# A change to a kernel

A Trainium2 kernel in raw Bass. Each change is traced through the code before it is run; then its result is given, and at the end why.

## The inputs

From the reference program:

~~~python
kernel_name = 'mk_flamingo_gated_d2_seqx_r8_daa9d4'
~~~

The reference program's inputs, by name, type and shape:

~~~text
x: float32 [16, 64, 256]
ctx_2048: float32 [16, 64, 256]
g_xattn: float32 [2]
g_ffn: float32 [2]
L0_xattn_ln_w: float32 [256]
L0_xattn_ln_b: float32 [256]
L0_xattn_wq: float32 [2048, 256]
L0_xattn_wq_scale: float32 []
L0_xattn_q_in_scale: float32 [256]
L0_xattn_wqx: float32 [2048, 256]
L0_xattn_wqx_scale: float32 []
L0_xattn_qx_in_scale: float32 [256]
L0_xattn_wk: float32 [1024, 256]
L0_xattn_wk_scale: float32 []
L0_xattn_k_in_scale: float32 [256]
L0_xattn_wv: float32 [1024, 256]
L0_xattn_wv_scale: float32 []
L0_xattn_v_in_scale: float32 [256]
L0_xattn_w_kv_x: float32 [2048, 256]
L0_xattn_qln_w: float32 [128]
L0_xattn_qln_b: float32 [128]
L0_xattn_kln_w: float32 [128]
L0_xattn_kln_b: float32 [128]
L0_xattn_qxln_w: float32 [128]
L0_xattn_qxln_b: float32 [128]
L0_xattn_kxln_w: float32 [128]
L0_xattn_kxln_b: float32 [128]
L0_xattn_wproj: float32 [256, 4096]
L0_xattn_proj_w_scale: float32 []
L0_xattn_proj_in_scale: float32 []
L0_xattn_proj_smooth: float32 [4096]
L0_ffn_router_w: float32 [32, 256]
L0_ffn_w_gate: float32 [32, 256, 96]
L0_ffn_w_up: float32 [32, 256, 96]
L0_ffn_w_down: float32 [32, 96, 256]
L1_xattn_gamma: float32 []
L1_ffn_gate_W_packed: int32 [2048, 128]
L1_ffn_gate_scales: float32 [2048, 8]
L1_ffn_up_W_packed: int32 [2048, 128]
L1_ffn_up_scales: float32 [2048, 8]
L1_ffn_down_W_packed: int32 [256, 1024]
L1_ffn_down_scales: float32 [256, 64]
~~~

## The kernel

This version passes the check below. Parts that the changes do not touch are left out, as marked.

~~~python
from contextlib import ExitStack
import numpy as np
import concourse.bass as bass
from concourse import mybir
ALU = mybir.AluOpType
ACT = mybir.ActivationFunctionType
AX = mybir.AxisListType
F32 = mybir.dt.float32
F32R = mybir.dt.float32r
BF16 = mybir.dt.bfloat16
U16 = mybir.dt.uint16
FP8 = mybir.dt.float8e4
I32 = mybir.dt.int32
P = 128
BATCH, SEQ, HID = 16, 64, 256
TOKENS = BATCH * SEQ
TILES = TOKENS // P
CH = HID // P
HEADS, GROUPS, HD = 16, 8, 128
HPG = HEADS // GROUPS
EPS = 1e-5
FP8_MAX = 448.0
V_LNW, V_LNB, V_IN, V_HLN, V_SMOOTH, V_SCALAR = 0, 2, 4, 12, 20, 52
S_WQ, S_WQX, S_WK, S_WV, S_PW, S_PI, S_GX0, S_GX1, S_GF0, S_GF1, S_GAMMA = range(V_SCALAR, V_SCALAR + 11)
N_VEC = V_SCALAR + 11
EXPERTS, EXPERT_ROWS = 32, 96
# ... lines 27 to 30 left out
def keep_busy(nc, k, bank, count):
    for _ in range(count):
        nc.tensor.matmul(k.ps[:, bank, :].rearrange("p (r n) -> p r n", r=4), k.ident[:],
                         k.ident[:].unsqueeze(1).broadcast_to([P, 4, P]), start=True, stop=True)
# ... lines 35 to 43 left out
def row_rstd(nc, pool, mv, rstd, half_neg, stats_in, s0, chain, c0, halves=(0, 1), twice=False):
    for f in halves:
        cols = slice(4 * f, 4 * f + 4)
        pool.wait_ge(stats_in, s0 + 8 * f + 8)
        nc.gpsimd.tensor_scalar(rstd[:, cols], mv[:, cols, 1], *((1.0 + EPS, EPS * EPS) if twice else (1.0, EPS)), ALU.mult, ALU.add
                                ).then_inc(chain, 1)
        pool.wait_ge(chain, c0 + 2 * f + 1)
        nc.gpsimd.tensor_tensor(rstd[:, cols], rstd[:, cols], half_neg[:, cols], ALU.pow).then_inc(chain, 1)
def row_scale(nc, dve, x, h, mv, rstd, rstd_in, d0, done, halves=(0, 1)):
    for n in range(4 * halves[0], 4 * halves[-1] + 4):
        if n % 4 == 0:
            dve.wait_ge(rstd_in, d0 + 2 * (n // 4) + 2)
        nc.vector.tensor_scalar(h[:, n, :], x[:, n, :], mv[:, n, 0:1], rstd[:, n:n + 1],
                                ALU.subtract, ALU.mult).then_inc(done, 1)
def round_to_fp8(nc, chain, y, e, out):
    chain(nc.vector.tensor_scalar(y, y, -FP8_MAX, FP8_MAX, ALU.max, ALU.min))
    chain(nc.vector.tensor_scalar(e.bitcast(U16), y.bitcast(U16), 0x7F80, None, ALU.bitwise_and))
    chain(nc.vector.tensor_scalar(e, e, 2.0 ** -6, 24.0, ALU.max, ALU.mult))
    chain(nc.vector.tensor_tensor(y, y, e, ALU.add))
    chain(nc.vector.tensor_tensor(out, y, e, ALU.subtract))
def gated_attention(nc, k, a):
    x, ident, vec, ps = k.x, k.ident, k.vec, k.ps
    with ExitStack() as st:
        sb = lambda name, shape, dt: st.enter_context(nc.sbuf_tensor(name, shape, dt))
        sem = lambda name: st.enter_context(nc.semaphore(name))
        ctx_in = sb("ctx_in", [P, CH, TOKENS], F32)
        h_rows = sb("h_rows", [P, TILES, HID], F32)
        stats = sb("stats", [P, TILES, 6], F32)
        mv = sb("mv", [P, TILES, 2], F32)
        row_std = sb("row_std", [P, TILES], F32)
# ... lines 74 to 77 left out
        xq = sb("xq", [P, 4, CH, TOKENS], F32R)
# ... lines 79 to 83 left out
        CENTRED = 6
        w_in = sb("w_in", [P, CH, NB * P], F32)
        w_mean = sb("w_mean", [P, CH, CENTRED], F32)
        wp_in = sb("wp_in", [P, 2 * HPG, HID], F32)
        wt_hi = sb("wt_hi", [P, 2, CH, NB * P], F32R)
        wt_lo = sb("wt_lo", [P, 2, CH, NB * P], F32R)
        wp_hi = sb("wp_hi", [P, 2 * HPG, HID], F32R)
        wp_lo = sb("wp_lo", [P, 2 * HPG, HID], F32R)
        qT = sb("qT", [P, 2, BATCH, HPG, SEQ], F32)
        kT = sb("kT", [P, 2, TOKENS], F32)
        v_rows = sb("v_rows", [P, 3, 4, 2 * HD], F32)
        qn = sb("qn", [P, 2, 6, HD], F32)
        square = sb("square", [P, 2, 6, HD], BF16)
        sumsq = sb("sumsq", [P, 2, 6], F32)
        rstd = sb("rstd6", [P, 2, 6], F32)
        mx = sb("mx", [P, 2, 8], F32)
        total = sb("total", [P, 2, 8], F32)
        probs = sb("probs", [P, 2, 8, SEQ], F32)
        pT = sb("pT", [P, 4, P], F32)
        y16 = scaled16[:].rearrange("p r c k n -> p r (c k n)")[:, :, 0:HPG * 512].rearrange("p r (h n) -> p r h n", h=HPG)
# ... lines 104 to 124 stand in the diff
                if g > 0:
                    sp.wait_ge(s["wt_lo_done"], CH * g)
                sp.dma_start(w_in[:], a["wt"][g]).then_inc(s["w_in"], 16)
            def load_output_weights(g):
                if g > 0:
                    sp.wait_ge(s["wp_lo_done"], g)
                sp.dma_start(wp_in[:], a["wp"][g]).then_inc(s["wp_in"], 16)
# ... lines 132 to 138 left out
            for g in range(1, GROUPS):
# ... lines 140 to 142 left out
        def _(pe):
            mm = nc.tensor.matmul
            def project(h, i):
                n, par = 4 * h + i, h // 2 % 2
                first, tokens = PROJ + 2 * (i % 2), slice((4 * (h % 2) + i) * P, (4 * (h % 2) + i) * P + P)
# ... lines 148 to 155 left out
                for bank, col, width, kind, wcol in ((0, 0, 256, 0, 0), (0, 256, 256, 1, 256), (1, 0, 128, 2, 512),
# ... lines 157 to 159 left out
                    else:
                        terms = [(xq[:, kind], wt_hi[:, par]), (xq[:, kind], wt_lo[:, par])]
                    steps = [(c, l, w) for c in range(CH) for l, w in terms]
                    for j, (c, left, w) in enumerate(steps):
                        last = mm(ps[:, first + bank, col:col + width], left[:, c, tokens], w[:, c, wcol:wcol + width],
                                  start=(j == 0), stop=(j == len(steps) - 1))
                last.then_inc(s["proj_ready"], 1)
            def turn_tile(h, i):
                n, bank = 4 * h + i, PROJ + 2 * (i % 2)
# ... lines 169 to 175 left out
            def scores(u, r):
                if 2 * u + r == 0:
                    pe.wait_ge(s["affine_done"], 4 * CH)
                if r == 0:
                    pe.wait_ge(s["tq_copied"], 2 * u + 2)
                    pe.wait_ge(s["tk_copied"], 4 * u + 4)
                if 2 * u + r > 0:
                    pe.wait_ge(s["shifted"], 2 * u + r)
                for b in range(8):
                    batch = 8 * (u % 2) + b
                    for head in range(HPG):
                        last = mm(ps[SEQ * head:SEQ * head + SEQ, S_BANK, b * SEQ:b * SEQ + SEQ], qT[:, r, batch, head, :],
                                  kT[:, r, batch * SEQ:batch * SEQ + SEQ], start=True, stop=True)
                last.then_inc(s["scores_ready"], 1)
            def turn_probs(u, r):
                pe.wait_ge(s["probs_ready"], 2 * u + r + 1)
                if 2 * u + r > 0:
                    pe.wait_ge(s["pt_copied"], 2 * u + r)
                for pair in range(4):
                    last = nc.tensor.transpose(ps[:, PT_BANK, pair * P:pair * P + P],
                                               probs[:, r, 2 * pair:2 * pair + 2, :].rearrange("p b t -> p (b t)"), ident[:])
                last.then_inc(s["pt_ready"], 1)
            def values(u, r):
# ... lines 199 to 213 stand in the diff
            def outputs(u):
                pe.wait_ge(s["catq_ready"], 2 * u + 2)
                pe.wait_ge(s["wp_lo_done"], u // 2 + 1)
                for j in range(2):
                    for q in range(2):
# ... lines 219 to 228 stand in the diff
                    project(h, 0)
                    project(h, 1)
                if is_unit(h - 2):
                    turn_probs(h - 2, 1)
                if is_unit(h - 1):
                    scores(h - 1, 0)
                if here:
                    turn_tile(h, 0)
                if is_unit(h - 2):
                    values(h - 2, 1)
                if is_unit(h - 1):
                    scores(h - 1, 1)
# ... lines 241 to 244 left out
                if is_unit(h - 1):
                    turn_probs(h - 1, 0)
                if is_unit(h - 2):
                    outputs(h - 2)
# ... lines 249 to 251 left out
                if is_unit(h - 1):
                    values(h - 1, 0)
            pe.wait_ge(s["ident_in"], 16)
            for q in range(4):
                pe.wait_ge(s["row_normed"], 2 * q + 2)
                for c in range(CH):
                    for t in range(2):
                        last = nc.tensor.transpose(ps[:, ROW_BANKS[q], c * 256 + t * P:c * 256 + t * P + P],
# ... lines 260 to 268 stand in the diff
                act.wait_ge(s["wt_centred"], CH * g + c + 1)
                for cols, kind in W_BLOCKS:
                    scale = 1.0 if kind is None else w_scale[:, CH * kind + c:CH * kind + c + 1]
                    last = nc.scalar.activation(wt_hi[:, g % 2, c, cols], w_in[:, c, cols], ACT.Copy, scale=scale)
                last.then_inc(s["wt_hi_done"], 1)
            def output_weights_high(g):
                act.wait_ge(s["wp_in"], 16 * g + 16)
                if g > 0:
                    act.wait_ge(s["out_ready"], 4 * g)
                nc.scalar.copy(wp_hi[:].rearrange("p f o -> p (f o)"), wp_in[:].rearrange("p f o -> p (f o)")
                               ).then_inc(s["wp_hi_done"], 1)
            def squares(h, i):
# ... lines 281 to 285 left out
                for j in range(6):
                    bank = PROJ + 2 * (i % 2) + j // 4
                    last = nc.scalar.activation(square[:, i % 2, j, :], ps[:, bank, (j % 4) * P:(j % 4) * P + P], ACT.Square,
                                                scale=float(HD) ** -0.5, accum_out=sumsq[:, i % 2, j:j + 1])
                last.then_inc(s["sq_done"], 1)
            def copy_values(h, i):
                if h >= 3:
                    act.wait_ge(s["pv_ready"], 4 * (h - 3) + 4)
                nc.scalar.copy(v_rows[:, h % 3, i, :], ps[:, PROJ + 2 * (i % 2) + 1, 256:512]).then_inc(s["v_copied"], 1)
            def keys(h, i):
                t = 4 * (h % 2) + i
                act.wait_ge(s["tk_ready"], 4 * h + i + 1)
                if i % 2:
                    for r in range(2):
                        nc.scalar.activation(qT[:, r, 2 * t:2 * t + 2].rearrange("p b h s -> p h b s"),
                                             ps[:, PROJ + 2, 256 * r:256 * r + 256].rearrange("p (h b s) -> p h b s", h=HPG, b=2),
                                             ACT.Identity, bias=vec[:, V_HLN + 2 * r + 1:V_HLN + 2 * r + 2],
                                             scale=vec[:, V_HLN + 2 * r:V_HLN + 2 * r + 1])
                for r in range(2):
                    last = nc.scalar.activation(kT[:, r, t * P:t * P + P], ps[:, PROJ + 2 * (i % 2) + 1, r * P:r * P + P],
                                                ACT.Identity, bias=vec[:, V_HLN + 5 + 2 * r:V_HLN + 6 + 2 * r],
                                                scale=vec[:, V_HLN + 4 + 2 * r:V_HLN + 5 + 2 * r])
                last.then_inc(s["tk_copied"], 1)
            def take(u, r):
                if u > 0:
                    act.wait_ge(s["catq_ready"], 2 * (u - 1) + r + 1)
# ... lines 312 to 318 stand in the diff
                    last.then_inc(s[f"cat_taken{r}"], 1)
            def exponent(u, r):
                act.wait_ge(s["shifted"], 2 * u + r + 1)
                nc.scalar.activation(probs[:, r], probs[:, r], ACT.Exp, scale=float(HD) ** -0.5).then_inc(s["exp_done"], 1)
            def probs_out(u, r):
                act.wait_ge(s["pt_ready"], 2 * u + r + 1)
                if 2 * u + r > 0:
                    act.wait_ge(s["pv_ready"], 4 * u + 2 * r)
                nc.scalar.copy(pT[:].rearrange("p q m -> p (q m)"), ps[:, PT_BANK, :]).then_inc(s["pt_copied"], 1)
            def step(h):
                g, here = h // 2, is_unit(h)
# ... lines 330 to 334 left out
                if is_unit(h - 2):
                    probs_out(h - 2, 1)
                if here:
                    keys(h, 0)
                if is_unit(h - 1):
                    exponent(h - 1, 0)
                if is_unit(h - 2):
                    take(h - 2, 1)
                if here:
                    keys(h, 1)
                if h % 2 == 1 and g + 1 < GROUPS:
                    weights_high(g + 1, 1)
                if h % 2 == 0 and h > 0 and g + 1 < GROUPS:
# ... lines 348 to 355 left out
                if is_unit(h - 1):
                    probs_out(h - 1, 0)
                    exponent(h - 1, 1)
# ... lines 359 to 363 left out
                if h % 2 == 1 and g < GROUPS:
                    output_weights_high(g)
                if is_unit(h - 1):
                    take(h - 1, 0)
            act.dma_start(vec[:], a["vec"]).then_inc(s["v_in"], 16)
            act.wait_ge(s["v_in"], 16)
            nc.scalar.activation(k.gain[:, :], vec[:, S_GX0:S_GF1 + 1], ACT.Tanh)
# ... lines 371 to 374 left out
            def scale_rows(q):
# ... lines 376 to 378 left out
                for c in range(CH):
                    nc.scalar.activation(lnT[:, c * 256:c * 256 + 256], ps[:, ROW_BANKS[q], c * 256:c * 256 + 256], ACT.Identity,
                                         bias=vec[:, V_LNB + c:V_LNB + c + 1], scale=vec[:, V_LNW + c:V_LNW + c + 1]
                                         ).then_inc(s["affine_done"], 1)
                if q >= 2:
                    act.wait_ge(s["quantised"], q - 1)
                for c in range(CH):
                    act.wait_ge(s["affine_done"], CH * q + c + 1)
# ... lines 387 to 399 stand in the diff
            nc.gpsimd.memset(k.half_neg[:], -0.5).then_inc(s["row_std_done"], 1)
            pool.wait_ge(s["row_std_done"], 1)
            row_rstd(nc, pool, mv, row_std, k.half_neg, s["stats_done"], 0, s["row_std_done"], 1, twice=True)
            nc.gpsimd.memset(acc[:], 0.0).then_inc(s["acc_zeroed"], 1)
            def rstd_of(h, i):
                n = 4 * h + i
# ... lines 406 to 408 left out
                nc.gpsimd.tensor_tensor(rstd[:, i % 2, :], sumsq[:, i % 2, :], k.eps[:, 0:6], ALU.add
# ... lines 410 to 413 left out
            def normalise_probs(u, r):
                pool.wait_ge(s["rtotal_done"], 2 * u + r + 1)
                nc.gpsimd.tensor_tensor(probs[:, r], probs[:, r], total[:, r, :].unsqueeze(2).broadcast_to([P, 8, SEQ]),
                                        ALU.mult).then_inc(s["probs_ready"], 1)
            def step(h):
                g, here = h // 2, is_unit(h)
                if here:
                    rstd_of(h, 0)
                    rstd_of(h, 1)
                if is_unit(h - 1):
                    normalise_probs(h - 1, 0)
                if here:
                    rstd_of(h, 2)
# ... lines 427 to 434 stand in the diff
                n = [0]
                def chain(ins):
                    n[0] += 1
                    if n[0] == 5:
                        ins.then_inc(s["quantised"], 1)
                    else:
# ... lines 441 to 445 left out
                round_to_fp8(nc, chain, scaled16[:, j % 2], power16[:], xq[:, :, :, j * 256:j * 256 + 256].rearrange("p k c n -> p c k n"))
            def sum_weights(g, c):
                if c == 0:
                    dve.wait_ge(s["w_in"], 16 * g + 16)
                nc.vector.tensor_reduce(w_mean[:, c, :], w_in[:, c, 0:CENTRED * P].rearrange("p (b d) -> p b d", b=CENTRED),
                                        AX.X, ALU.add).then_inc(s["wt_summed"], 1)
            def centre_weights(g, c):
                dve.wait_ge(s["wt_summed"], CH * g + c + 1)
                rows = w_in[:, c, 0:CENTRED * P].rearrange("p (b d) -> p b d", b=CENTRED)
                nc.vector.scalar_tensor_tensor(rows, w_mean[:, c, :].unsqueeze(2).broadcast_to([P, CENTRED, HD]), -1.0 / HD, rows,
                                               ALU.mult, ALU.add).then_inc(s["wt_centred"], 1)
            def weights_low(g, c):
                dve.wait_ge(s["wt_hi_done"], CH * g + c + 1)
                for cols, kind in W_BLOCKS:
                    low, high = wt_lo[:, g % 2, c, cols], wt_hi[:, g % 2, c, cols].bitcast(F32)
                    if kind is None:
                        last = nc.vector.tensor_tensor(low, w_in[:, c, cols], high, ALU.subtract)
                    else:
                        last = nc.vector.scalar_tensor_tensor(low, w_in[:, c, cols], w_scale[:, CH * kind + c:CH * kind + c + 1], high,
                                                              ALU.mult, ALU.subtract)
                last.then_inc(s["wt_lo_done"], 1)
            def output_weights_low(g):
                dve.wait_ge(s["wp_hi_done"], g + 1)
                nc.vector.tensor_tensor(wp_lo[:].rearrange("p f o -> p (f o)"), wp_in[:].rearrange("p f o -> p (f o)"),
                                        wp_hi[:].rearrange("p f o -> p (f o)").bitcast(F32), ALU.subtract).then_inc(s["wp_lo_done"], 1)
            def normalise(h, i):
                n, bank = 4 * h + i, PROJ + 2 * (i % 2)
# ... lines 473 to 475 left out
                nc.vector.tensor_tensor(qn[:, i % 2, 0:4, :], ps[:, bank, :].rearrange("p (h d) -> p h d", h=4),
                                        rstd[:, i % 2, 0:4].unsqueeze(2).broadcast_to([P, 4, HD]), ALU.mult)
                dve.wait_ge(s["v_copied"], n + 1)
                nc.vector.tensor_tensor(qn[:, i % 2, 4:6, :], ps[:, bank + 1, 0:256].rearrange("p (h d) -> p h d", h=2),
                                        rstd[:, i % 2, 4:6].unsqueeze(2).broadcast_to([P, 2, HD]), ALU.mult
                                        ).then_inc(s["normed"], 1)
            def queries(h, i):
                t = 4 * (h % 2) + i
                dve.wait_ge(s["tq_ready"], 4 * h + i + 1)
                for r in range(2):
                    last = nc.vector.tensor_scalar(qT[:, r, 2 * t:2 * t + 2].rearrange("p b h s -> p h b s"),
                                                   ps[:, PROJ + 2 * (i % 2), 256 * r:256 * r + 256].rearrange("p (h b s) -> p h b s", h=HPG, b=2),
                                                   vec[:, V_HLN + 2 * r:V_HLN + 2 * r + 1],
                                                   vec[:, V_HLN + 2 * r + 1:V_HLN + 2 * r + 2], ALU.mult, ALU.add)
                last.then_inc(s["tq_copied"], 1)
            def shift(u, r):
                dve.wait_ge(s["scores_ready"], 2 * u + r + 1)
                scores = ps[:, S_BANK, :].rearrange("p (b t) -> p b t", b=8)
                nc.vector.tensor_reduce(mx[:, r, :], scores, AX.X, ALU.max).then_inc(s["max_done"], 1)
                dve.wait_ge(s["max_done"], 2 * u + r + 1)
                if u > 0:
                    dve.wait_ge(s["pt_ready"], 2 * u + r - 1)
                nc.vector.tensor_tensor(probs[:, r], scores, mx[:, r, :].unsqueeze(2).broadcast_to([P, 8, SEQ]),
                                        ALU.subtract).then_inc(s["shifted"], 1)
            def totals(u, r):
                dve.wait_ge(s["exp_done"], 2 * u + r + 1)
                nc.vector.tensor_reduce(total[:, r, :], probs[:, r], AX.X, ALU.add).then_inc(s["total_done"], 1)
                dve.wait_ge(s["total_done"], 2 * u + r + 1)
# ... lines 504 to 510 stand in the diff
                    steps[0] += 1
                    if steps[0] == 5:
                        ins.then_inc(s["catq_ready"], 1)
# ... lines 514 to 525 stand in the diff
                if here:
                    normalise(h, 0)
                if is_unit(h - 1):
                    shift(h - 1, 0)
                if here:
                    normalise(h, 1)
                    queries(h, 0)
                if is_unit(h - 1):
                    totals(h - 1, 0)
# ... lines 535 to 542 left out
                if is_unit(h - 2):
                    quantise(h - 2, 1)
                if is_unit(h - 1):
                    shift(h - 1, 1)
                if here:
                    normalise(h, 2)
                if is_unit(h - 2):
                    add_outputs(h - 2, 0)
                if here:
                    normalise(h, 3)
                if is_unit(h - 2):
                    add_outputs(h - 2, 1)
                if here:
                    queries(h, 2)
                if ahead and h % 2 == 1:
# ... lines 558 to 570 stand in the diff
            nc.vector.reciprocal(r_in[:], vec[:, V_IN:V_IN + 8]).then_inc(s["params_ready"], 1)
            nc.vector.reciprocal(r_smooth[:], vec[:, V_SMOOTH:V_SMOOTH + 2 * HEADS].rearrange("p (a h) -> p a h", a=2)
                                 ).then_inc(s["params_ready"], 1)
            for t in range(4):
                nc.vector.tensor_scalar(w_scale[:, CH * t:CH * t + CH], vec[:, V_IN + CH * t:V_IN + CH * t + CH],
                                        vec[:, S_WQ + t:S_WQ + t + 1], None, ALU.mult).then_inc(s["params_ready"], 1)
# ... lines 577 to 580 left out
            quantise_rows(0)
            for c in range(CH):
                weights_low(0, c)
            for c in range(CH):
                dve.wait_ge(s["c_high"], c + 1)
                nc.vector.tensor_tensor(ctx_lo[:, c, :], ctx_in[:, c, :], ctx_hi[:, c, :].bitcast(F32), ALU.subtract
# ... lines 587 to 600 stand in the diff
        sem = lambda n: st.enter_context(nc.semaphore(name + n))
        self.nc, self.k, self.interleaved = nc, k, interleaved
        self.h = sb("h", [P, TILES, HID], F32)
        self.stats = sb("stats", [P, TILES, 6], F32)
        self.mv = sb("mv", [P, TILES, 2], F32)
        self.rstd = sb("rstd", [P, TILES], F32)
# ... lines 607 to 614 left out
    def vector_low(self, dve):
        nc, k = self.nc, self.k
        for j in range(2 * CH):
# ... lines 618 to 620 left out
            nc.vector.tensor_tensor(k.hT_lo[:, c, cols], k.ps[:, j, :], k.hT_hi[:, c, cols].bitcast(F32), ALU.subtract
                                    ).then_inc(self.low, 1)
    def tensor(self, pe):
        nc, k = self.nc, self.k
        for j in range(2 * CH):
            half, c = divmod(j, CH)
            if self.interleaved and j == CH:
                keep_busy(nc, k, 7, 2)
            pe.wait_ge(self.normed, 4 * half + 4)
            for t in range(4):
                rows = self.h[:, half * 4 + t, :]
                src = rows.rearrange("p (j c) -> p c j", c=CH)[:, c, :] if self.interleaved else rows[:, c * P:c * P + P]
                last = nc.tensor.transpose(k.ps[:, j, t * P:t * P + P], src, k.ident[:])
# ... lines 634 to 640 left out
C_HEADS, C_DIM, C_PARTS = 8, 8, 4
C_ROWS = C_DIM * C_PARTS
C_GROUP = P // C_ROWS
class Context:
    def __init__(self, nc, k, a, st):
        sb = lambda n, shape, dt: st.enter_context(nc.sbuf_tensor("context_" + n, shape, dt))
        self.nc, self.k, self.a = nc, k, a
        self.rows = sb("rows", [P, TILES, HID], F32)
# ... lines 649 to 654 left out
        self.mx = sb("mx", [P, CH, P], F32)
# ... lines 656 to 659 left out
    def sync(self, sp):
        a = self.a
        sp.dma_start(self.rows[:], a["ctx"].rearrange("b s d -> (b s) d").rearrange("(n p) d -> p n d", p=P)).then_inc(self.rows_in, 16)
# ... lines 663 to 676 left out
    def gpsimd(self, pool):
# ... lines 678 to 681 left out
        for par in range(2):
            for head in range(C_HEADS):
                col = 2 * C_DIM + head // 2 % 2
                nc.gpsimd.memset(self.vmask[:, par, :, head, col:col + 1], 1.0)
def split_high(copy, split, rows, first, last, done):
    for par in range(2):
        dst = split[0:64].rearrange("p (n b) f -> p n b f", b=2)[:, first:last, par]
        copy(dst, rows[64 * par:64 * par + 64, first:last]).then_inc(done, 1)
# ... lines 690 to 695 left out
class Router:
    def __init__(self, nc, k, a, st):
        sb = lambda n, shape, dt: st.enter_context(nc.sbuf_tensor("route_" + n, shape, dt))
# ... lines 699 to 707 left out
        self.col = sb("col", [P, TILES], F32)
# ... lines 709 to 714 left out
    def tensor_logits(self, pe):
        nc, k, E = self.nc, self.k, EXPERTS
        pe.wait_ge(self.split, 2)
        for n in range(TILES):
            steps = [(c, l, w) for c in range(CH) for l, w in ((k.hT_hi, self.r_hi), (k.hT_hi, self.r_lo), (k.hT_lo, self.r_hi))]
# ... lines 720 to 730 left out
    def scalar_exponent(self, act):
        act.wait_ge(self.shifted, 1)
# ... lines 733 to 736 left out
    def vector_split(self, dve):
# ... lines 738 to 742 left out
        nc.vector.tensor_tensor(self.r_lo[:], self.r_rows[:], self.r_hi[:].bitcast(F32), ALU.subtract).then_inc(self.split, 1)
    def vector_choose(self, dve):
        nc, probs, rest, top, col, parts, step = self.nc, self.probs, self.rest, self.top, self.col, self.parts, self.chain_step
# ... lines 746 to 748 left out
        def chain(ins):
# ... lines 750 to 754 left out
        nc.vector.tensor_tensor(probs[:], logits, over(col[:]), ALU.subtract).then_inc(self.shifted, 1)
# ... lines 756 to 777 left out
class FourBitWeights:
    WALL = 6 * 2 * P
    def __init__(self, nc, k, a, st):
        sb = lambda n, shape, dt: st.enter_context(nc.sbuf_tensor("ffn_" + n, shape, dt))
# ... lines 782 to 790 left out
        self.values = sb("values", [P, 3, HID], U16)
# ... lines 792 to 799 left out
    def unpack(self, dve, j, b, part, free):
        nc, s, n = self.nc, self.s, [0]
        def chain(ins):
# ... lines 803 to 822 left out
    def vector_stats_ahead(self, dve, x_done):
        dve.wait_ge(x_done, TILES // 2)
# ... lines 825 to 840 left out
def gated_mlp(nc, k, a, name, moe, gain):
    NBLK = 3 if moe else 2
    STEPS = 8
    WG, WD = NBLK * P, NBLK * HID
    WALL = 2 * CH * WG + WD
    ps, x, ident = k.ps, k.x, k.ident
    func = ACT.Silu if moe else ACT.Gelu_apprx_tanh
    G_BANK, U_BANK, R_BANK, OUT = 0, 1, 2, 4
    with ExitStack() as st:
        sb = lambda n, shape, dt: st.enter_context(nc.sbuf_tensor(name + n, shape, dt))
# ... lines 851 to 872 left out
        def _(sp):
# ... lines 874 to 891 left out
            if not moe:
# ... lines 893 to 896 left out
                sp.wait_ge(s["stored"], 16 * (TILES // 2))
# ... lines 898 to 918 left out
        def _(pe):
            mm = nc.tensor.matmul
# ... lines 921 to 925 left out
            def half_block(j, b, blk, half, first=False):
# ... lines 927 to 930 left out
                for sem_free, sem_ready, bank, base in (("act_done", "g_ready", G_BANK, 0), (used, "u_ready", U_BANK, CH * WG)):
                    if not first:
                        pe.wait_ge(s[sem_free], v)
                    steps = [(c, w, h) for c in range(CH) for w, h in ((w_hi, k.hT_hi), (w_lo, k.hT_hi), (w_hi, k.hT_lo))]
                    for n, (c, w, h) in enumerate(steps):
                        col = base + c * WG + blk * P
# ... lines 937 to 949 left out
            def down(j, b, blk, half):
                v = 2 * NBLK * (2 * j + b) + 2 * blk + half
                pe.wait_ge(s["in_lo_done"], v + 1)
                for o in range(CH):
                    for w, h in ((w_hi, in_hi), (w_lo, in_hi), (w_hi, in_lo)):
                        col = 2 * CH * WG + blk * HID + o * P
# ... lines 956 to 958 left out
            def steps(j, first):
# ... lines 960 to 985 left out
        def _(act):
# ... lines 987 to 1006 left out
            def steps(j, first):
# ... lines 1008 to 1041 left out
        def _(dve):
            def unit(j, b, blk, half, first):
# ... lines 1044 to 1048 left out
                if moe:
                    nc.vector.tensor_tensor(act_g[:, half, :], act_g[:, half, :], ps[:, U_BANK, :], ALU.mult).then_inc(s["gated"], 1)
                    dve.wait_ge(s["gated"], v + 1)
                    dve.wait_ge(s["r_ready"], v + 1)
                    nc.vector.tensor_tensor(inner[:, half, :], act_g[:, half, :], ps[:, R_BANK, :], ALU.mult).then_inc(s["inner_done"], 1)
                else:
                    nc.vector.tensor_tensor(inner[:, half, :], act_g[:, half, :], ps[:, U_BANK, :], ALU.mult).then_inc(s["inner_done"], 1)
# ... lines 1056 to 1058 left out
            def steps(j, first):
# ... lines 1060 to 1084 left out
            for q in range(TILES // 2):
                dve.wait_ge(s["turned"], q + 1)
                rows = x[:, 2 * q:2 * q + 2, :].rearrange("p t o -> p (t o)")
# ... lines 1088 to 1093 left out
        sb = lambda n, shape, dt: st.enter_context(nc.sbuf_tensor("moe_" + n, shape, dt))
# ... lines 1095 to 1100 left out
        sb = lambda n, shape, dt: st.enter_context(nc.sbuf_tensor("ffn_" + n, shape, dt))
# ... lines 1102 to 1106 left out
def channel_attention(nc, k, a):
    x, ident, vec, ps = k.x, k.ident, k.vec, k.ps
    k.late_stack = ExitStack()
    k.ffn = FourBitWeights(nc, k, a, k.late_stack)
    with ExitStack() as st:
        sb = lambda name, shape, dt: st.enter_context(nc.sbuf_tensor("ca_" + name, shape, dt))
        sem = lambda name: st.enter_context(nc.semaphore("ca_" + name))
        gain = sb("gain", [P, 1], F32)
# ... lines 1115 to 1120 left out
        spread, minus, mx, vmask = k.context.spread, k.context.minus, k.context.mx, k.context.vmask
# ... lines 1122 to 1156 left out
        def _(pe):
            mm = nc.tensor.matmul
# ... lines 1159 to 1170 left out
            def row_scores(b, pair):
                n = a_use(b, pair)
                if pair % 2 == 0:
                    pe.wait_ge(s["b_taken"], b_use["rows", b, pair // 2] + 1)
                if n >= 2:
                    pe.wait_ge(s["a_taken"], n - 1)
                for qt in range(CH):
                    for e in range(2):
                        group, rows = cut(2 * pair + e)
                        last = mm(ps[:, A_BANK + 2 * (n % 2) + e, qt * HID:qt * HID + HID], qk_rows[rows, b % 3, group, 0, qt * P:qt * P + P],
                                  qk_rows[rows, b % 3, group, 1, :], start=True, stop=True)
                last.then_inc(s["a_ready"], 1)
            def turn_maxima(b):
                n = a_use(b, TURN)
                pe.wait_ge(s["a_taken"], n)
                for qt in range(CH):
                    last = nc.tensor.transpose(ps[:, A_BANK + 2 * (n % 2), qt * P:qt * P + P], mx[:, qt, :], ident[:])
                last.then_inc(s["a_ready"], 1)
            def column_scores(b, pair):
                n = b_use["head", b, 2 * pair]
                if pair == 0:
                    pe.wait_ge(s["a_taken"], a_use(b, TURN) + 1)
                pe.wait_ge(s["b_taken"], n - 1)
                for e in range(2):
                    group, rows = cut(2 * pair + e)
                    mm(ps[:, B_BANK + (n + e) % 3, :].rearrange("p (c n) -> p c n", c=CH), minus[rows, group, :],
                       mT[rows, b % 2, :].unsqueeze(1).broadcast_to([C_ROWS, CH, HID]), start=True, stop=False)
                for c in range(CH):
                    for e in range(2):
                        group, rows = cut(2 * pair + e)
                        last = mm(ps[:, B_BANK + (n + e) % 3, c * HID:c * HID + HID], qk_rows[rows, b % 3, group, 1, c * P:c * P + P],
                                  qk_rows[rows, b % 3, group, 0, :], start=False, stop=(c == CH - 1))
                        if c == CH - 1:
                            last.then_inc(s["b_ready"], 1)
            def weigh(b, turn):
                pe.wait_ge(s["b_taken"], b_use["head", b, 4 * turn + 3] + 1)
                if turn == 0:
                    pe.wait_ge(s["values_set"], b + 1)
                    if b > 0:
                        pe.wait_ge(s["out_taken"], b)
                for c in range(CH):
                    for quarter in range(4):
                        t, e = divmod(quarter, 2)
                        last = mm(ps[32 * quarter:32 * quarter + 32, OUT_BANK, 0:HID], vmask[:, b % 2, c, 2 * turn + t + 4 * e, :],
                                  probs[:, 4 * turn + quarter, c * HID:c * HID + HID],
                                  start=(turn == 0 and c == 0), stop=(turn == 1 and c == CH - 1))
                last.then_inc(s["pv_done"], 1)
            keep_busy(nc, k, OUT_BANK, 5)
# ... lines 1219 to 1225 left out
            for pair in range(2, PAIRS):
                row_scores(0, pair)
                keep_busy(nc, k, OUT_BANK, 1)
            turn_maxima(0)
            row_scores(1, 0)
            for b in range(BATCH):
                if b + 2 < BATCH:
                    replicate(b + 2, 0)
# ... lines 1234 to 1244 stand in the diff
                if b + 2 < BATCH:
                    replicate(b + 2, 1)
                weigh(b, 0)
                if b + 1 < BATCH:
                    turn_maxima(b + 1)
                if b + 2 < BATCH:
                    row_scores(b + 2, 0)
                column_scores(b, 3)
            weigh(BATCH - 1, 1)
        @block.scalar
        def _(act):
            def take_rows(b, group):
                n = b_use["rows", b, group]
                act.wait_ge(s["b_ready"], n + 1)
                nc.scalar.copy(qk_rows[:, b % 3, group].rearrange("p w n -> p (w n)"), ps[:, B_BANK + n % 3, :]).then_inc(s["b_taken"], 1)
            def exponent(b, head):
                n = b_use["head", b, head]
                act.wait_ge(s["b_ready"], n + 1)
                if b > 0 and head % 4 == 0:
                    act.wait_ge(s["pv_done"], 2 * (b - 1) + head // 4 + 1)
                nc.scalar.activation(probs[:, head, :], ps[:, B_BANK + n % 3, :], ACT.Exp, scale=float(C_DIM) ** -0.5
                                     ).then_inc(s["b_taken"], 1)
# ... lines 1267 to 1272 left out
            for b in range(BATCH):
                if b + 2 < BATCH:
                    take_rows(b + 2, 0)
                for head in range(6):
                    exponent(b, head)
                if b + 2 < BATCH:
                    take_rows(b + 2, 1)
                for head in range(6, C_HEADS):
                    exponent(b, head)
            k.ffn.scalar_ahead(act)
        @block.gpsimd
        def _(pool):
            def values(b):
                if b >= 2:
                    pool.wait_ge(s["pv_done"], 2 * (b - 1))
                flat = vmask[:, b % 2].rearrange("p c h m -> p c (h m)")
                for head in range(C_HEADS):
                    col = head * C_ROWS + head // 2 % 2 * C_DIM
                    src = cT[:, :, 64 * b + head * C_DIM:64 * b + head * C_DIM + C_DIM]
                    last = nc.gpsimd.tensor_copy(flat[:, :, col:col + C_DIM], src)
                last.then_inc(s["values_set"], 1)
            row_rstd(nc, pool, mv, rstd, k.half_neg, s["stats_done"], 0, s["rstd_step"], 0)
            pool.wait_ge(k.context.turned_in, 16)
            values(0)
            values(1)
            pool.wait_ge(s["row_normed"], TILES)
            for par in range(2):
                pool.wait_ge(*((s["values_set"], 2) if par == 0 else (s["rest_high"], 1)))
                dst = split[0:64].rearrange("p (n b) f -> p n b f", b=2)[:, FIRST_TILES:TILES, par]
                nc.gpsimd.tensor_copy(dst, h[64 * par:64 * par + 64, FIRST_TILES:TILES]).then_inc(s["rest_high"], 1)
# ... lines 1303 to 1307 left out
        def _(dve):
# ... lines 1309 to 1327 left out
            def scale_values(b):
                dve.wait_ge(s["inverted"], b + 1)
                to = slice(64 * (b % 2), 64 * (b % 2) + 64)
                for t in range(2):
                    rows = slice(64 * t, 64 * t + 64)
                    dst = weighed[to, :].rearrange("p (b r t d) -> p t b r d", r=2, t=2, d=C_DIM)[:, t]
                    src = turned[rows, :].rearrange("p (b h r d) -> p h b r d", h=2, r=2, d=C_DIM)[:, 0]
# ... lines 1335 to 1341 left out
            def add_values(i):
                dve.wait_ge(s["turned_back"], i + 1)
                nc.vector.tensor_tensor(x[:, i, :], x[:, i, :], part[:], ALU.add).then_inc(s["weighed"], 1)
            row_stats(nc, dve, x, stats, mv, s["stats_done"], 0)
            nc.vector.tensor_scalar(gain[:], vec[:, S_GAMMA:S_GAMMA + 1], k.gain[:, 1:2], None, ALU.mult).then_inc(s["gain_ready"], 1)
# ... lines 1347 to 1385 left out
def build(nc, a, out, stages):
    k = Core()
    k.out = out
    with ExitStack() as ctx:
        sb = lambda name, shape, dt: ctx.enter_context(nc.sbuf_tensor(name, shape, dt))
        k.x = sb("x_rows", [P, TILES, HID], F32)
        k.ident = sb("ident", [P, P], F32)
        k.vec = sb("vec", [P, N_VEC], F32)
        k.gain = sb("gain", [P, 4], F32)
        k.eps = sb("eps", [P, 8], F32)
        k.half_neg = sb("half_neg", [P, 8], F32)
        k.ps = ctx.enter_context(nc.psum_tensor("ps", [P, 8, 512], F32))
        for stage in stages:
            stage(nc, k, a)
def pack_vectors(v):
    col = lambda n: np.ascontiguousarray(np.asarray(v[n]).reshape(-1, P).T)
# ... lines 1402 to 1411 left out
def lay_out(inputs):
# ... lines 1413 to 1437 left out
    rows = np.arange(EXPERTS * EXPERT_ROWS) // EXPERT_ROWS
# ... lines 1439 to 1458 left out
~~~

## The check

Each version is built for the chip and then run in the instruction-level simulator with its race detector on. The run must end, and the outputs must be finite and agree with the reference within bounds. A version can fail by a data race, a semaphore race, a deadlock, NaN or inf, wrong values, a read of memory that it has not written, or a refusal by the build. The simulator fills memory that was never written with NaN and refuses most reads of bytes that still belong to an earlier tile.

## Change 1, to the kernel above

~~~diff
--- before.py
+++ after.py
@@ -104,21 +104,30 @@
         e16 = power16[:].rearrange("p c k n -> p (c k n)")[:, 0:HPG * 512].rearrange("p (h n) -> p h n", h=HPG)
         catq = sb("catq", [P, 2, HPG, 512], F32R)
         acc = sb("acc", [P, TILES, HID], F32)
+        out_scale = sb("out_scale", [P, 1], F32)
         names = ("x_in0", "x_in1", "c_in", "v_in", "ident_in", "stats_done", "row_std_done", "row_normed", "c_high",
                  "c_low", "params_ready", "rows_turned", "affine_done", "scaled", "x_round", "quantised",
                  "w_in", "wp_in", "wt_summed", "wt_centred", "wt_hi_done", "wt_lo_done", "wp_hi_done", "wp_lo_done",
                  "proj_ready", "sq_done", "rstd_step", "rstd_ready", "normed", "v_copied", "tq_ready", "tk_ready",
                  "tq_copied", "tk_copied", "scores_ready", "max_done", "shifted", "exp_done", "total_done",
                  "rtotal_done", "probs_ready", "pt_ready", "pt_copied", "pv_ready", "cat_taken0", "cat_taken1", "round_step", "catq_ready",
-                 "out_ready", "out_added", "acc_zeroed", "fin_step")
+                 "out_ready", "out_added", "acc_zeroed", "fin_step", "acc_scaled", "last_ready")
         s = {n: sem("g_" + n) for n in names}
         block = st.enter_context(nc.Block())
         PROJ, S_BANK, PT_BANK, CAT_BANK = 0, 4, 5, 6
         ROW_BANKS = (4, 5, 6, 7)
         UNITS = 2 * GROUPS
         W_BLOCKS = ((slice(0, 256), 0), (slice(256, 512), 1), (slice(512, 640), 2), (slice(640, 896), None), (slice(896, 1024), 3))
+        LAST = UNITS - 1
+        LAST_BANKS = (4, 5, 2, 3)
         def is_unit(u):
             return 0 <= u < UNITS
+        def cat_bank(u, r):
+            return PROJ + 2 if (u, r) == (LAST, 0) else CAT_BANK
+        def out_bank(u):
+            return PROJ if u == LAST - 1 else CAT_BANK
+        def catq_of(u):
+            return xq[:, 0].rearrange("p r (h n) -> p r h n", h=HPG) if u == LAST else catq
         @block.sync
         def _(sp):
             def load_weights(g):
@@ -199,15 +208,17 @@
                 pe.wait_ge(s["pt_copied"], 2 * u + r + 1)
                 if r == 0:
                     pe.wait_ge(s["v_copied"], 4 * u + 4)
-                    if u > 0:
+                    if 0 < u < LAST:
                         pe.wait_ge(s["out_added"], 2 * u)
+                elif u < LAST:
+                    pe.wait_ge(s["cat_taken0"], 2 * u + 2)
                 else:
-                    pe.wait_ge(s["cat_taken0"], 2 * u + 2)
+                    pe.wait_ge(s["cat_taken1"], 2 * u)
                 col = (1 - r) * HD
                 for pair in range(4):
                     for b in range(2):
                         rows = slice(64 * b, 64 * b + 64)
-                        last = mm(ps[:, CAT_BANK + b, pair * P:pair * P + P], v_rows[rows, u % 3, pair, col:col + HD],
+                        last = mm(ps[:, cat_bank(u, r) + b, pair * P:pair * P + P], v_rows[rows, u % 3, pair, col:col + HD],
                                   pT[rows, pair, :], start=True, stop=True)
                         if pair == 3:
                             last.then_inc(s["pv_ready"], 1)
@@ -219,10 +230,35 @@
                         t = 2 * j + q
                         steps = [(f, w) for f in range(2 * HPG) for w in (wp_hi, wp_lo)]
                         for n, (f, w) in enumerate(steps):
-                            last = mm(ps[:, CAT_BANK + j, q * HID:q * HID + HID],
+                            last = mm(ps[:, out_bank(u) + j, q * HID:q * HID + HID],
                                       catq[:, f // HPG, f % HPG, t * P:t * P + P], w[:, f, :],
                                       start=(n == 0), stop=(n == len(steps) - 1))
                     last.then_inc(s["out_ready"], 1)
+            def last_outputs(r):
+                pe.wait_ge(s["catq_ready"], 2 * LAST + r + 1)
+                if r == 0:
+                    pe.wait_ge(s["wp_lo_done"], GROUPS)
+                    pe.wait_ge(s["shifted"], 2 * UNITS)
+                    pe.wait_ge(s["pt_copied"], 2 * UNITS)
+                for t in range(4):
+                    steps = [(h, w) for h in range(HPG) for w in (wp_hi, wp_lo)]
+                    for n, (h, w) in enumerate(steps):
+                        last = mm(ps[:, LAST_BANKS[t], 0:HID], catq_of(LAST)[:, r, h, t * P:t * P + P], w[:, HPG * r + h, :],
+                                  start=(r == 0 and n == 0), stop=(r == 1 and n == len(steps) - 1))
+                    if r == 1:
+                        last.then_inc(s["last_ready"], 1)
+            def tail():
+                scores(LAST, 0)
+                turn_probs(LAST - 1, 1)
+                scores(LAST, 1)
+                values(LAST - 1, 1)
+                turn_probs(LAST, 0)
+                values(LAST, 0)
+                turn_probs(LAST, 1)
+                values(LAST, 1)
+                outputs(LAST - 1)
+                last_outputs(0)
+                last_outputs(1)
             def step(h):
                 here = is_unit(h)
                 if here:
@@ -260,9 +296,10 @@
                                                    h_rows[:, 2 * q + t, c * P:c * P + P], ident[:])
                 last.then_inc(s["rows_turned"], 1)
             pe.wait_ge(s["c_low"], CH)
-            for h in range(UNITS + 2):
+            for h in range(UNITS):
                 step(h)
-            keep_busy(nc, k, 2, 3)
+            tail()
+            keep_busy(nc, k, CAT_BANK, 3)
         @block.scalar
         def _(act):
             def weights_high(g, c):
@@ -312,7 +349,7 @@
                 for j in range(2):
                     act.wait_ge(s["pv_ready"], 4 * u + 2 * r + j + 1)
                     dst = y16[:, r].rearrange("p h (q b s) -> p b q h s", q=4, b=2)[:, j]
-                    src = ps[:, CAT_BANK + j, :].rearrange("p (q h s) -> p q h s", q=4, h=HPG)
+                    src = ps[:, cat_bank(u, r) + j, :].rearrange("p (q h s) -> p q h s", q=4, h=HPG)
                     for h in range(HPG):
                         head = HPG * (u // 2) + h
                         last = nc.scalar.activation(dst[:, :, h, :], src[:, :, h, :], ACT.Copy, scale=r_smooth[:, r, head:head + 1])
@@ -387,13 +424,23 @@
                     for t in range(4):
                         nc.scalar.activation(scaled16[:, q % 2, c, t, :], lnT[:, c * 256:c * 256 + 256], ACT.Copy,
                                              scale=r_in[:, CH * t + c:CH * t + c + 1]).then_inc(s["scaled"], 1)
+            def tail():
+                exponent(LAST, 0)
+                probs_out(LAST - 1, 1)
+                take(LAST - 1, 1)
+                exponent(LAST, 1)
+                probs_out(LAST, 0)
+                take(LAST, 0)
+                probs_out(LAST, 1)
+                take(LAST, 1)
             scale_rows(0)
             for c in range(CH):
                 weights_high(0, c)
             scale_rows(1)
             scale_rows(2)
-            for h in range(UNITS + 2):
+            for h in range(UNITS):
                 step(h)
+            tail()
         @block.gpsimd
         def _(pool):
             nc.gpsimd.memset(k.eps[:], EPS)
@@ -427,8 +474,17 @@
                     rstd_of(h, 3)
                 if is_unit(h - 1):
                     normalise_probs(h - 1, 1)
-            for h in range(UNITS + 1):
+            def tail():
+                g = GROUPS - 1
+                pool.wait_ge(s["wp_hi_done"], g + 1)
+                for f in range(2 * HPG):
+                    last = nc.gpsimd.tensor_tensor(wp_lo[:, f, :], wp_in[:, f, :], wp_hi[:, f, :].bitcast(F32), ALU.subtract)
+                last.then_inc(s["wp_lo_done"], 1)
+                normalise_probs(LAST, 0)
+                normalise_probs(LAST, 1)
+            for h in range(UNITS):
                 step(h)
+            tail()
         @block.vector
         def _(dve):
             def quantise_rows(j):
@@ -504,7 +560,7 @@
                 nc.vector.reciprocal(total[:, r, :], total[:, r, :]).then_inc(s["rtotal_done"], 1)
             def quantise(u, r):
                 dve.wait_ge(s[f"cat_taken{r}"], 2 * u + 2)
-                if u > 0:
+                if 0 < u < LAST:
                     dve.wait_ge(s["out_ready"], 2 * u)
                 steps = [0]
                 def chain(ins):
@@ -514,12 +570,41 @@
                     else:
                         ins.then_inc(s["round_step"], 1)
                         dve.wait_ge(s["round_step"], 4 * (2 * u + r) + steps[0])
-                round_to_fp8(nc, chain, y16[:, r], e16, catq[:, r])
+                round_to_fp8(nc, chain, y16[:, r], e16, catq_of(u)[:, r])
             def add_outputs(u, j):
                 dve.wait_ge(s["out_ready"], 2 * u + j + 1)
                 at = 4 * (u % 2) + 2 * j
                 rows = acc[:, at:at + 2, :].rearrange("p t o -> p (t o)")
-                nc.vector.tensor_tensor(rows, rows, ps[:, CAT_BANK + j, :], ALU.add).then_inc(s["out_added"], 1)
+                nc.vector.tensor_tensor(rows, rows, ps[:, out_bank(u) + j, :], ALU.add).then_inc(s["out_added"], 1)
+            def add_to_rows(first, count):
+                rows = x[:, first:first + count, :].rearrange("p t o -> p (t o)")
+                nc.vector.scalar_tensor_tensor(rows, acc[:, first:first + count, :].rearrange("p t o -> p (t o)"), out_scale[:, 0:1],
+                                               rows, ALU.mult, ALU.add).then_inc(s["acc_scaled"], 1)
+            def tail():
+                half = TILES // 2
+                totals(LAST - 1, 1)
+                nc.vector.tensor_scalar(out_scale[:], vec[:, S_PW:S_PW + 1], vec[:, S_PI:S_PI + 1], k.gain[:, 0:1],
+                                        ALU.mult, ALU.mult).then_inc(s["fin_step"], 1)
+                shift(LAST, 0)
+                dve.wait_ge(s["fin_step"], 1)
+                dve.wait_ge(s["out_added"], 2 * (LAST - 1))
+                add_to_rows(half, half)
+                totals(LAST, 0)
+                shift(LAST, 1)
+                quantise(LAST - 1, 0)
+                totals(LAST, 1)
+                quantise(LAST - 1, 1)
+                quantise(LAST, 0)
+                quantise(LAST, 1)
+                for j in range(2):
+                    add_outputs(LAST - 1, j)
+                dve.wait_ge(s["out_added"], 2 * LAST)
+                add_to_rows(0, half)
+                dve.wait_ge(s["acc_scaled"], 2)
+                for t in range(half):
+                    dve.wait_ge(s["last_ready"], t + 1)
+                    nc.vector.scalar_tensor_tensor(x[:, half + t, :], ps[:, LAST_BANKS[t], 0:HID], out_scale[:, 0:1], x[:, half + t, :],
+                                                   ALU.mult, ALU.add)
             def step(h):
                 g, here = h // 2, is_unit(h)
                 ahead = g + 1 < GROUPS
@@ -558,13 +643,13 @@
                     weights_low(g + 1, 1)
                 if ahead and h % 2 == 0:
                     centre_weights(g + 1, 1)
-                if h % 2 == 1 and g < GROUPS:
+                if h % 2 == 1 and h < LAST:
                     output_weights_low(g)
-                if is_unit(h - 1):
+                if is_unit(h - 1) and h < LAST:
                     totals(h - 1, 1)
                 if h == 0:
                     quantise_rows(3)
-                if is_unit(h - 1):
+                if is_unit(h - 1) and h < LAST:
                     quantise(h - 1, 0)
             row_stats(nc, dve, x, stats, mv, s["stats_done"], 0, ready=lambda n: (s[f"x_in{n // 4}"], 16))
             dve.wait_ge(s["v_in"], 16)
@@ -587,14 +672,9 @@
                                         ).then_inc(s["c_low"], 1)
             quantise_rows(1)
             dve.wait_ge(s["acc_zeroed"], 1)
-            for h in range(UNITS + 2):
+            for h in range(UNITS):
                 step(h)
-            nc.vector.tensor_scalar(mx[:, 0, 0:1], vec[:, S_PW:S_PW + 1], vec[:, S_PI:S_PI + 1], k.gain[:, 0:1],
-                                    ALU.mult, ALU.mult).then_inc(s["fin_step"], 1)
-            dve.wait_ge(s["fin_step"], 1)
-            dve.wait_ge(s["out_added"], 4 * GROUPS)
-            nc.vector.scalar_tensor_tensor(x[:].rearrange("p t o -> p (t o)"), acc[:].rearrange("p t o -> p (t o)"),
-                                           mx[:, 0, 0:1], x[:].rearrange("p t o -> p (t o)"), ALU.mult, ALU.add)
+            tail()
 class TurnedNorm:
     def __init__(self, nc, k, st, name, interleaved):
         sb = lambda n, shape, dt: st.enter_context(nc.sbuf_tensor(name + n, shape, dt))
@@ -1234,11 +1314,11 @@
                 if b + 1 < BATCH:
                     row_scores(b + 1, 1)
                 column_scores(b, 0)
+                if b > 0:
+                    weigh(b - 1, 1)
                 if b + 1 < BATCH:
                     row_scores(b + 1, 2)
                 column_scores(b, 1)
-                if b > 0:
-                    weigh(b - 1, 1)
                 if b + 1 < BATCH:
                     row_scores(b + 1, 3)
                 column_scores(b, 2)
~~~

### Trace

1. The hunks, in order.
 - Setup: `out_scale` [P,1] F32; semaphores `acc_scaled` and `last_ready`; `LAST`=15; `LAST_BANKS`=(4,5,2,3). `cat_bank(15,0)`=2, `out_bank(14)`=0, and `catq_of(15)` is a view of `xq[:, 0]`.
 - PE `values`: waits change for u=15, and the bank comes from `cat_bank`. `outputs` takes its bank from `out_bank`. `last_outputs` and `tail` are new. The loop stops at h=15, and `keep_busy` moves from bank 2 to bank 6.
 - ACT: `take` source bank, plus a tail.
 - Pool: the eighth `wp_lo` subtraction, plus a tail.
 - DVE: `quantise` wait and destination, `add_outputs` bank, `add_to_rows`, a tail, and three calls guarded by `h < LAST`.
 - Channel attention: `weigh(b - 1, 1)` goes before `row_scores(b + 1, 2)` and `column_scores(b, 1)`.

2. Setup. `xq[:, 0]` is [P,2,1024], and (h n) with h=2 gives n=512, the shape of `catq`. Both are F32R. Growth is 4 bytes per partition, and the semaphore names go from 52 to 54 in this stage. Three coefficients remain as before: S_PW, S_PI and gain. `out_scale` is needed because `mx` is still used by `shift(15, ·)`.

3. Is every old step 16/17 call covered exactly once? After h=15, PE has done `turn_probs(14,0)`, `outputs(13)` and `values(14,0)`. Its tail supplies scores 15, turns (14,1),(15,0),(15,1), the same three values, and outputs 14 and 15. ACT step 15 ends with `take(14,0)`, and its tail supplies the rest. DVE skips `totals(14,1)` and `quantise(14,0)` in step 15, and the tail has both. `round_step` and `catq_ready` need order (13,1),(14,0),(14,1),(15,0),(15,1), which holds. Some lines of the step bodies are left out; the printed calls balance.

4. Can the tails deadlock? Walk by values.
 - PE `scores(15,0)`: shifted≥30 from `shift(14,1)`, tq_copied 32 (two calls per h), tk_copied 64.
 - DVE `totals(14,1)`: exp_done 30, from ACT step 15. Pool then gives probs_ready 30.
 - DVE `shift(15,0)`: scores_ready 31, pt_ready≥29. ACT `exponent(15,0)` follows with shifted 31.
 - PE `turn_probs(14,1)`: probs_ready 30, pt_copied≥29 or more exactly `2*14+1`=29. Then `scores(15,1)` on shifted 31.
 - ACT `probs_out(14,1)`: pt_ready 30, pv_ready≥58 from `values(14,0)`. PE `values(14,1)`: pt_copied 30, cat_taken0 30. ACT `take(14,1)`: catq_ready≥28, pv 59 and 60.
 - DVE `totals(15,0)`, then `shift(15,1)` with scores_ready 32 and pt_ready 30. ACT `exponent(15,1)` gives exp_done 32.
 - DVE `quantise(14,0)`: cat_taken0 30, out_ready 28, giving catq_ready 29.
 - Pool: wp_hi_done 8, then probs_ready 31 and 32. PE turn (15,0), ACT `probs_out(15,0)` with pv_ready 60, PE `values(15,0)` with pt_copied 31, ACT `take(15,0)` with catq_ready 29 and pv 61, 62.
 - PE turn (15,1) with pt_copied 31; `probs_out(15,1)` with pv 62; `values(15,1)` with pt_copied 32 and cat_taken1≥30; `take(15,1)` with catq_ready 30.
 - `quantise(15,0)` and `(15,1)` give 31 and 32. PE `outputs(14)` needs 30. No wait looks backwards into a later instruction of its own chain.

5. Pool subtraction. `output_weights_high(7)` waits out_ready 28, which is `outputs(13)`, so wp_hi and wp_lo have no reader left when Pool writes. `wp_in` group 7 was awaited by ACT before `wp_hi_done` 8. All operands are SBUF. The four Pool instructions read nothing the others wrote, each core takes them in order, and the last completes on all cores.

6. Is `wp_lo_done` a semaphore race, with DVE giving 7 and Pool the eighth? DVE runs h=1,3,…,13. The waits for ≥7 are in `load_output_weights(7)`, `outputs(12)` and `outputs(13)`. Pool's increment follows wp_hi_done 8, which follows wp_in 128 (after the sync wait) and out_ready 28 (after both PE waits). No wait can be met by the wrong increment.

7. PSUM bank reuse.
 - Banks 2,3 for `values(15,0)`: projection and turned-tile readers finished by tq_copied 32 and tk_copied 64, awaited in `scores(15,0)`; squares, values and normalise reads precede the turns.
 - Banks 0,1 for `outputs(14)`: same waits.
 - Banks 6,7 for `values(15,1)`: last reader `take(14,1)`, and cat_taken1≥30 closes it. Unit 14's outputs no longer go there, so dropping out_added for u=15 is sound.
 - `last_outputs`: bank 4 by shifted 32, bank 5 by pt_copied 32, banks 2,3 by catq_ready 31, which follows cat_taken0 32.
 - `keep_busy` on bank 6: `take(15,1)` finished before catq_ready 32.

8. Accumulation in `last_outputs`. Each t owns one bank. r=0,n=0 has start; the r=1 terms add with no other start in that bank. The Trainium skill's PSUM page says a start clears bits over the whole bank in its quadrants, and here only one group is open per bank. The index `HPG * r + h` equals the old f. `last_ready` reaches t+1 after bank t is complete, while PE goes on to another bank.

9. Does writing `xq[:, 0]` race with projections? `quantise(15,0)` waits cat_taken0 32, after pv_ready 62, behind all projection matmuls on PE. The skill's TensorE page says matmuls complete in program order, so those reads are over.

10. Scratch y16/e16: `take(15,0)` waits catq_ready 29, so y16[:,0] is free. e16 is rewritten by step two of `quantise(15,0)`, only after round_step from its first step. VectorE is a strict FIFO, so the fifth step of `quantise(14,1)` is past. 

11. Final sum. At out_added 28, acc rows 4–7 hold odd units through 13; `add_to_rows(4,4)` is complete for them. Unit 14 writes acc rows 0–3 (at=0,2), and out_added 30 precedes `add_to_rows(0,4)`. Then acc_scaled 2 orders x before the four adds of unit 15, tiles 4+t. `fin_step` 1 covers `out_scale`. Each of those adds has one PSUM tensor input, which VectorE permits. The arithmetic equals x + scale·acc.

12. Total and probs reuse: `totals(15,0)` overwrites total[:,0] after `shift(15,0)`, which awaited pt_ready 29, after Pool's probs_ready 29. This orders it.

13. Channel attention. The moved `weigh` waits for `exponent(b-1,7)`. For b=1 that needs `column_scores(0,3)` and the earlier replicate, all issued in iteration 0. `exponent(0,4)` has no pv wait; for later b it needs pv_done 2(b-1), from the `weigh(b-2,1)` issued an iteration earlier. The pv_done order is still (b-1,0),(b-1,1),(b,0). Its accumulation in OUT_BANK meets no other start between turns. Nothing new is circular: its only wait is on ACT.

14. No fault emerges. The riskiest access is PE's overwrite of banks 4, 5, 2 and 3 in `last_outputs(0)`, closed by `pe.wait_ge(s["shifted"], 2 * UNITS)`, the pt_copied wait and catq_ready 31. Remaining doubt lies in left-out step lines. The forecast is that the version passes.

Verdict before the run: it passes the check (chance of passing: 90 in 100).

### Result

The version passed the check. It also gave the right result on a Trainium2 chip.

## Why change 1 passed

A near version failed with a data race:

~~~text
PsumBankConflict: PSUM bank conflict (core 0): PE WRITE(ps) and the earlier DVE READ(ps) both use PSUM bank 0, partitions 0-31, and nothing orders them: the earlier instruction is DVE instruction #682 and engine PE is only synchronized with DVE instructions through #681.
Prior Instruction I-7007 : DVE TensorTensor wait:S[g_out_ready]>=29 out=[dt.float32@acc_set:[[2048, 128], [1, 512]]] in=[dt.float32@acc_set:[[2048, 128], [1, 512]], dt.float32@ps_set:[[4096, 128], [1, 512]]] op=AluOpType.add  update:S[g_out_added]++1
[cut]
~~~

From that version to this one:

~~~diff
--- before.py
+++ after.py
@@ -300,5 +300,5 @@
                 step(h)
             tail()
-            keep_busy(nc, k, 0, 3)
+            keep_busy(nc, k, CAT_BANK, 3)
         @block.scalar
         def _(act):
~~~

The easiest place to break is the last PE work of the stage. `outputs(LAST - 1)` now writes `out_bank(14)`, which is `PROJ`: banks 0 and 1. DVE reads them in `add_outputs`, and PE has no later wait on `out_added`.

In the near version `keep_busy(nc, k, 0, 3)` wrote bank 0. The message names that pair: PE WRITE against the DVE TensorTensor that waits `S[g_out_ready]>=29`, which is `add_outputs(14, 0)`. PE was ordered only through DVE #681. By the code's order that is the last step of `quantise(15, 1)`, whose `catq_ready` 32 `last_outputs(1)` awaits; #682 follows it.

Here the filler goes to `CAT_BANK`, bank 6. Its last reader is ACT in `take(15, 1)`. `quantise(15, 1)` waits `cat_taken1` 32 before it yields `catq_ready` 32, so PE is ordered behind that read. The last DVE read of bank 6, `add_outputs(13, 0)`, is covered by `out_added` 28 in `values(14, 0)`. Bank 2, used by the old `keep_busy(nc, k, 2, 3)`, would now hold sums in `LAST_BANKS` that DVE still has to read; not run.

The deciding rule, in the message and the skill's PSUM page: two engines' accesses to one bank and quadrant must be ordered.

The trace in hindsight. The forecast was right. Step 7 decided it, with "`take(15,1)` finished before catq_ready 32"; that is the line that parts this version from the near one, though step 14 ranked the `last_outputs` banks as riskier. Step 7's claim that the "squares, values and normalise reads precede the turns" rests partly on left-out lines, as does step 3's count of the step bodies. The pass, in the simulator and on the chip, settles the doubt left about those lines for this program.

To carry over. When a pipeline's last results move to other PSUM banks, recheck filler matmuls issued after them: the filler's bank needs its last reader ordered before PE by a wait PE has already passed.
